# A change to a kernel

A Trainium2 kernel in raw Bass. Each change is traced through the code before it is run; then its result is given, and at the end why.

## The inputs

From the reference program:

~~~python
kernel_name = 'mk_conv_preact_d2_conv_nchw1024_r2_dc38d5'
_drawn_inputs = setup_inputs
def setup_inputs(seed: int=0):
    np.random.seed(seed)
    _w = jnp.asarray
    def _rec_inputs():
        import jax
        import jax.numpy as jnp
        _gk = jax.random.key(seed)
        x = -0.000125 + 0.9999 * jax.random.normal(jax.random.fold_in(_gk, 1), (8, 512, 32, 32), jnp.float32)
        return x
    x = _rec_inputs()
    def _L0_conv_setup():
        import jax, jax.numpy as jnp
        import numpy as np
        CS = 5
        PAD = CS // 2
        EPS = 1e-12
        key = jax.random.key(seed)
        k1, k2, k3 = jax.random.split(key, 3)
        B, C, H, W = (8, 512, 32, 32)
        OC, INC = (512, C + CS * CS)
        feature = jax.random.normal(k1, (B, C, H, W), dtype=jnp.float32)
        conv_w = jax.random.normal(k2, (OC, INC), dtype=jnp.float32) * 0.02
        conv_b = jax.random.normal(k3, (OC,), dtype=jnp.float32) * 0.02
        return {'feature': feature, 'conv_w': conv_w, 'conv_b': conv_b}
    _L0_conv_all = _L0_conv_setup()
    _L0_conv_in = {k: v for k, v in _L0_conv_all.items() if k in ('conv_w', 'conv_b')}
    del _L0_conv_all
    def _L1_conv_setup():
        import jax, jax.numpy as jnp
        import numpy as np
        K = 5
        PAD = K // 2
        EPS = 1e-12
        key = jax.random.key(seed)
        k1, k2, k3 = jax.random.split(key, 3)
        b, c, h, w = (8, 512, 32, 32)
        out_ch = 512
        feature = jax.random.normal(k1, (b, c, h, w), dtype=jnp.float32)
        conv_w = jax.random.normal(k2, (out_ch, c + K * K), dtype=jnp.float32) * 0.02
        conv_b = jax.random.normal(k3, (out_ch,), dtype=jnp.float32) * 0.02
        return {'feature': feature, 'conv_w': conv_w, 'conv_b': conv_b}
    _L1_conv_all = _L1_conv_setup()
    _L1_conv_in = {k: v for k, v in _L1_conv_all.items() if k in ('conv_w', 'conv_b')}
    del _L1_conv_all
    return {'x': x, 'L0_conv_conv_w': _L0_conv_in['conv_w'], 'L0_conv_conv_b': _L0_conv_in['conv_b'], 'L1_conv_conv_w': _L1_conv_in['conv_w'], 'L1_conv_conv_b': _L1_conv_in['conv_b']}
def setup_inputs(seed=0):
    import zlib
    import numpy as np
    out = dict(_drawn_inputs(seed))
    spreads = {}
    factors = {'L0_conv_conv_b': 4.569, 'L1_conv_conv_b': 4.788}
    for name, (base, spread) in spreads.items():
        noise = np.random.default_rng([zlib.crc32(name.encode()), seed]).standard_normal(out[name].shape)
        drawn = base * np.exp(spread * noise) if base else spread * noise
        out[name] = jnp.asarray(drawn.astype(out[name].dtype))
    for name, factor in factors.items():
        out[name] = (out[name] * factor).astype(out[name].dtype)
    return out
~~~

## The kernel

This version passes the check below. Parts that the changes do not touch are left out, as marked.

~~~python
from contextlib import ExitStack
import concourse.bass as bass
from concourse import mybir
ALU = mybir.AluOpType
ACT = mybir.ActivationFunctionType
AX = mybir.AxisListType
F32 = mybir.dt.float32
F16 = mybir.dt.float16
I32 = mybir.dt.int32
P = 128
HALF = 512
BATCHES, LAYERS = 8, 2
UNITS = BATCHES * LAYERS
LEAD = 2
RING = 4
V_SCALE = 256.0
W_SCALE = 1024.0
def unit_layer(u):
    if u <= LEAD:
        return 0
    return 1 if u % 2 or u > UNITS - LEAD - 2 else 0
def unit_batch(u):
    if u <= LEAD:
        return u
    if unit_layer(u) == 0:
        return (u + LEAD) // 2
    return (u - LEAD - 1) // 2 if u < UNITS - LEAD else u - BATCHES
ORDER = [(unit_layer(u), unit_batch(u)) for u in range(UNITS)]
assert sorted(ORDER) == [(l, b) for l in range(LAYERS) for b in range(BATCHES)]
def build(nc, x, w0, b0, w1, b1, out):
    B, C, HI, WI = x.shape
    PIX = HI * WI
    KT = C // P
    CI = w0.shape[1]
    S = 5
    R = S // 2
    NS = S * S
    GROUP = C // 32
    ROWS = P // WI
    BLOCKS = PIX // P
    BAND = (ROWS + 2 * R) * WI
    PAIRS = BLOCKS // 2
    REACH = 2 * R * WI + S
    CENTRE = R * WI + R
    SPAN = HALF // WI
    PW = WI + 2 * R
    PSZ = PW * (HI + 2 * R)
    BACK = 64
    NROWS = BACK + NS + 1
    MIR = (HI - 1) * PW + WI
    GPAD = 64
    GSZ = GPAD + BLOCKS * P * BAND + GPAD
    GROUPS = 2 * KT
    BN = 6
# ... lines 55 to 57 left out
    x_v = x.rearrange("b (t p) h w -> b p t (h w)", p=P)
    out_v = out.rearrange("b (t p) h w -> b p t (h w)", p=P)
    ctx = ExitStack()
    with ctx:
        def sb(name, shape, dt):
            return ctx.enter_context(nc.sbuf_tensor(name, shape, dt))
        def ps(name, shape, dt):
            return ctx.enter_context(nc.psum_tensor(name, shape, dt))
        def sem(name):
            return ctx.enter_context(nc.semaphore(name))
        band_dram = nc.dram_tensor("band_dram", (2, GSZ), F32)
        rows_dram = nc.dram_tensor("rows_dram", (2, (NS + 1) * PSZ), F32)
        xs = sb("xs", [P, RING, KT, PIX], F32)
        opnd = sb("opnd", [P, RING, 2, KT, PIX], F16)
        wh = sb("wh", [P, LAYERS, KT, C], F16)
        whh = sb("whh", [P, LAYERS, KT, C], F16)
        wl = sb("wl", [P, LAYERS, KT, C], F16)
        wvol = sb("wvol", [P, LAYERS, C], F16)
        vol = sb("vol", [P, PIX], F16)
        v2 = sb("v2", [P, 2, PIX], F32)
        band = sb("band", [P, PAIRS, HALF], F32)
        skew = sb("skew", [P, BLOCKS, REACH], F32)
        nbr = sb("nbr", [P, BLOCKS, NROWS], F32)
        rows = sb("rows", [NROWS, PSZ], F32)
        mirror = sb("mirror", [NS, HI * PW], F32)
        rn_far = sb("rn_far", [NS, HI * PW], F32)
        rn_own = sb("rn_own", [NS, HI * PW], F32)
        corr = sb("corr", [NS, PIX], F32)
        act_out = sb("act_out", [P, 2, HALF], F32)
        ident = sb("ident", [P, P], F32)
        avg = sb("avg", [P, P], F32)
# ... lines 89 to 103 left out
        wup = sb("wup", [P, LAYERS, KT], F32)
        wdown = sb("wdown", [P, LAYERS, KT], F32)
        bias = sb("bias", [P, LAYERS, KT], F32)
        w_raw = [opnd[:, RING - LAYERS + l, :, :, :].rearrange("p a t n -> p (a t n)").bitcast(F32)
                 [:, 0:KT * CI].rearrange("p (t n) -> p t n", t=KT) for l in range(LAYERS)]
        conv_ps = ps("conv_ps", [P, 4, HALF], F32)
        gram_ps = ps("gram_ps", [P, 2, HALF], F32)
        turn_ps = ps("turn_ps", [P, 2, HALF], F32)
        const_step = sem("const_step")
        pads_out = sem("pads_out")
        w_in = [sem(f"w_in{l}") for l in range(LAYERS)]
        x_in = [[sem(f"x_in{q}_{t}") for t in range(KT)] for q in range(2)]
        x_out = [sem(f"x_out{t}") for t in range(KT)]
        w_step = sem("w_step")
        w_scaled = sem("w_scaled")
        w_turned = sem("w_turned")
        w_high = sem("w_high")
        w_half = sem("w_half")
        w_low = sem("w_low")
# ... lines 123 to 129 left out
        gram = sem("gram")
        band_sb = sem("band_sb")
# ... lines 132 to 140 left out
        corr_step = sem("corr_step")
        vol_high = sem("vol_high")
        vol_low = sem("vol_low")
        conv = sem("conv")
        relu = sem("relu")
        x_sum = sem("x_sum")
        CONSTS = 11
        BN_STEPS = KT + KT + 2
        GN_STEPS = 11
        RN_STEPS = 8
        CORR_STEPS = 3
        W_STEPS = 5
        W_HIGHS = KT + 2
        W_LOWS = KT + 1
        def wait(eng, s, value):
            if not isinstance(value, int) or value > 0:
                eng.wait_ge(s, value)
        def ring_slot(b):
            return b % RING
        def slots(eng, step):
            for k in range(-1, UNITS + 1):
                step(k, k, 0)
        def valid(u):
            return 0 <= u < UNITS
        def w_turned_at(l, n):
            return conv_ps[:, n, :] if l == 0 and n < KT else gram_ps[:, n % 2, :]
        FIRST_AT = lambda k0: 0 if k0 == 1 else 2
        V2_ON_POOL = (0, 1)
        AFFINE_AT = lambda k0: 0 if k0 > 1 else FIRST_AT(k0)
        NORM_AT = lambda k0: {0: 4, 1: 1}.get(k0, 2)
        TURN_AT = lambda k0: 5 if k0 == 0 else 4
        HOLD = 1
        W_AT = 3
        block = ctx.enter_context(nc.Block())
        @block.sync
        def _(sp):
            def load(b, slot, q):
                for t in range(KT):
                    sp.dma_start(xs[:, slot, t, :], x_v[b, :, t, :]).then_inc(x_in[q][t], 16)
            def load_weights(l):
                sp.dma_start(w_raw[l], weights[l].rearrange("(t p) c -> p t c", p=P)).then_inc(w_in[l], 16)
                with nc.allow_non_contiguous_dma(reason="512 bias values, once"):
                    sp.dma_start(bias[:, l, :], biases[l].rearrange("(t p) -> p t", p=P)).then_inc(w_in[l], 16)
            load(0, 0, 0)
            load(1, 1, 1)
            for l in range(LAYERS):
                load_weights(l)
            sp.wait_ge(const_step, CONSTS)
            for q in range(2):
                sp.dma_start(band_dram[q:q + 1, 0:GPAD], rows[0:1, 0:GPAD]).then_inc(pads_out, 16)
                sp.dma_start(band_dram[q:q + 1, GSZ - GPAD:GSZ], rows[0:1, 0:GPAD]).then_inc(pads_out, 16)
            sp.wait_ge(pads_out, 64)
            sp.wait_ge(bn_step, BN_STEPS)
            load(2, 2, 0)
            def tile_out(k, k0, i, t):
                b = unit_batch(k0 - 1) + 2 * i
                sp.wait_ge(x_sum, GROUPS * (k - 1) + 2 * t + 2)
                sp.dma_start(out_v[b, :, t, :], xs[:, ring_slot(b), t, :]).then_inc(x_out[t], 16)
            def tile_in(k, k0, i, t):
                b_0 = unit_batch(k0 - 1)
                b = b_0 + 2 * i
                if b_0 + RING < BATCHES:
                    sp.wait_ge(x_out[t], 16 * (b + 1))
                    sp.dma_start(xs[:, ring_slot(b), t, :], x_v[b + RING, :, t, :]).then_inc(x_in[b_0 % 2][t], 16)
            def band_through_dram(k, q):
                for p in range(PAIRS):
                    sp.wait_ge(band_sb, PAIRS * k + p + 1)
                    dst = bass.AP(band_dram, q * GSZ + GPAD + 2 * p * P * BAND,
                                  [[BAND, P], [P * BAND, 2], [1, BAND]])
                    sp.dma_start(dst, band[:, p, :].rearrange("p (a n) -> p a n", a=2)).then_inc(band_out, 16)
                sp.wait_ge(band_out, 16 * PAIRS * (k + 1))
                src = bass.AP(band_dram, q * GSZ + GPAD - R, [[BAND + 1, P], [P * BAND, BLOCKS], [1, REACH]])
                sp.dma_start(skew[:, :, :], src).then_inc(skew_in, 16)
# ... lines 214 to 217 left out
                             rows[BACK:NROWS, :]).then_inc(rows_out, 16)
            def views_from_dram(k, q):
                sp.wait_ge(rows_out, 16 * (k + 1))
                base = q * (NS + 1) * PSZ
                sp.dma_start(mirror[:, 0:MIR],
                             bass.AP(rows_dram, base, [[S * PSZ + 1, S], [PSZ + PW, S], [1, MIR]])
                             ).then_inc(mirror_in, 16)
# ... lines 225 to 228 left out
                             bass.AP(rows_dram, base + NS * PSZ + R * PW + R, [[0, NS], [1, MIR]])
                             ).then_inc(mirror_in, 16)
            def step(k, k0, i):
                finished = valid(k0 - 1) and unit_layer(k0 - 1) == 1
                if valid(k0):
                    band_through_dram(k, k0 % 2)
                if k0 == 0:
                    sp.wait_ge(bn_step, 2 * BN_STEPS)
                    load(3, 3, 1)
                if finished:
                    tile_out(k, k0, i, 0)
                    tile_in(k, k0, i, 0)
                    tile_out(k, k0, i, 1)
                if valid(k0):
                    rows_to_dram(k, k0 % 2)
                if finished:
                    tile_in(k, k0, i, 1)
                if valid(k0):
                    views_from_dram(k, k0 % 2)
                if finished:
                    for t in range(2, KT):
                        tile_out(k, k0, i, t)
                    for t in range(2, KT):
                        tile_in(k, k0, i, t)
            slots(sp, step)
            for t in range(KT):
                sp.wait_ge(x_out[t], 16 * BATCHES)
        @block.gpsimd
        def _(pool):
# ... lines 258 to 270 left out
            pool.memset(rows[:, :], 0.0).then_inc(const_step, 1)
            pool.memset(band[:, 0, 0:R * WI], 0.0).then_inc(const_step, 1)
            pool.memset(band[:, PAIRS - 1, HALF - R * WI:HALF], 0.0).then_inc(const_step, 1)
            pool.memset(vol[:, :], 0.0).then_inc(const_step, 1)
            pool.memset(wvol[:, :, :], 0.0).then_inc(const_step, 1)
            pool.memset(nbr[:, :, NS:BACK], 0.0).then_inc(const_step, 1)
            def scaled_weights(l):
                pool.wait_ge(w_step, W_STEPS * (l + 1))
                for m in range(KT):
                    last = pool.tensor_scalar(w_raw[l][:, m, :], w_raw[l][:, m, :], wup[:, l, m:m + 1], W_SCALE,
                                              ALU.mult, ALU.mult)
                last.then_inc(w_scaled, 1)
            def half_weights(l):
                for t in range(KT):
                    pool.wait_ge(w_high, W_HIGHS * l + t + 1)
                    pool.tensor_scalar(whh[:, l, t, :], wh[:, l, t, :], 0.5, 1.0, ALU.mult, ALU.mult
                                       ).then_inc(w_half, 1)
            def correlation(k):
                own = rows[0:NS, :].rearrange("s (h w) -> s h w", w=PW)[:, R:R + HI, R:R + WI]
                mir, far, near = (a[:, :].rearrange("s (h w) -> s h w", w=PW)[:, :, 0:WI]
                                  for a in (mirror, rn_far, rn_own))
                dst = corr[:, :].rearrange("s (h w) -> s h w", w=WI)
                pool.wait_ge(mirror_in, 48 * (k + 1))
                pool.wait_ge(rows_v, k + 1)
                pool.wait_ge(rows_a, k + 1)
                pool.tensor_tensor(mir, mir, near, ALU.mult).then_inc(corr_step, 1)
                wait(pool, vol_low, k)
                wait(pool, vol_high, 2 * k)
                pool.tensor_tensor(dst, own, far, ALU.mult).then_inc(corr_step, 1)
                pool.wait_ge(corr_step, CORR_STEPS * k + 2)
                pool.tensor_tensor(dst, dst, mir, ALU.add).then_inc(corr_step, 1)
            def double_tiles(u):
                pool.wait_ge(gn_step, GN_STEPS * (u + 1))
                for t in range(KT):
                    wait(pool, low, KT * u + t - 1)
                    pool.tensor_scalar(v2[:, t % 2, :], xs[:, ring_slot(unit_batch(u)), t, :],
                                       affine[:, 1, 0, t:t + 1], affine[:, 1, 1, t:t + 1], ALU.mult, ALU.add
                                       ).then_inc(twice, 1)
            def step(k, k0, i):
                if k0 == 0:
                    scaled_weights(0)
                if k0 + 1 in V2_ON_POOL:
                    double_tiles(k0 + 1)
                if k0 == 0:
                    half_weights(0)
                if valid(k0):
                    correlation(k)
                if k0 == 0:
                    scaled_weights(1)
                    half_weights(1)
            slots(pool, step)
        @block.tensor
        def _(pe):
# ... lines 324 to 329 left out
            def turn_weights(l, n):
                pe.wait_ge(w_scaled, l + 1)
                bank = w_turned_at(l, n)
                if l == 0 and n == KT:
                    pe.wait_ge(band_sb, PAIRS * 2)
                if l == 1:
                    pe.wait_ge(w_low, W_LOWS + max(n - 1, 0))
                for m in range(KT):
                    cols = slice(n * P, (n + 1) * P) if n < KT else slice(C, CI)
                    last = pe.transpose(bank[0:cols.stop - cols.start, m * P:(m + 1) * P],
                                        w_raw[l][:, m, cols], ident[:, :])
                last.then_inc(w_turned, 1)
            def channels(u, slot, l, g):
                m, n = g // 2, g % 2
                wait(pe, relu, GROUPS * u + g - 3)
                for t in range(KT):
                    for w, part in ((wh, 0), (wl, 0), (whh, 1)):
                        pe.matmul(conv_ps[:, g % 4, :], w[:, l, t, m * P:(m + 1) * P],
                                  opnd[:, slot, part, t, n * HALF:(n + 1) * HALF],
                                  start=(t == 0 and w is wh), stop=False)
            def volume(l, g):
                m, n = g // 2, g % 2
                pe.matmul(conv_ps[:, g % 4, :], wvol[0:96, l, m * P:(m + 1) * P],
                          vol[0:96, n * HALF:(n + 1) * HALF], start=False, stop=True).then_inc(conv, 1)
            def step(k, k0, i):
                if valid(k0):
                    slot = k0 % RING
                    pe.wait_ge(high, KT * (k + 1))
                    pe.wait_ge(low, KT * (k + 1))
                    if k0 == 2:
                        pe.wait_ge(w_low, W_LOWS * LAYERS)
                    for p in range(PAIRS):
                        wait(pe, band_sb, PAIRS * k + p - 1)
                        for j in range(2 * p, 2 * p + 2):
# ... lines 364 to 371 left out
                                                     start=(t == 0 and part == 0),
                                                     stop=(t == KT - 1 and part == 1))
                        last.then_inc(gram, 1)
                u0 = k0 - 1
                if valid(u0):
                    u = k - 1
                    l = unit_layer(u0)
                    slot = u0 % RING
                for g in range(GROUPS):
                    if valid(k0 + 1) and g == (1 if k0 == 1 else 2):
                        average(k + 1)
                    if k0 == 0 and g == 3:
                        for n in range(KT):
                            turn_weights(0, n)
                    if k0 == 1 and g == 1:
                        turn_weights(0, KT)
                    if k0 == 1 and g >= W_AT:
                        turn_weights(1, g - W_AT)
                    if valid(k0) and g == TURN_AT(k0):
                        pe.wait_ge(rn_step, RN_STEPS * (k + 1))
# ... lines 392 to 394 left out
                            last = pe.transpose(turn_ps[0:NROWS, j * P // HALF, j * P % HALF:j * P % HALF + P],
                                                nbr[:, j, :], ident[:, :])
                        last.then_inc(turned, 1)
                    if not valid(u0):
                        continue
                    if u0 in (0, LEAD + 1) and g == 0:
                        pe.wait_ge(w_half, KT * (l + 1))
                        pe.wait_ge(w_low, W_LOWS * l + KT)
                    channels(u, slot, l, g)
                    hold = 3 if u0 == UNITS - 1 else HOLD
                    if u0 in (0, LEAD + 1) and g == hold:
                        pe.wait_ge(w_low, W_LOWS * (l + 1))
                    if g == hold:
                        pe.wait_ge(vol_high, 2 * (u + 1))
                        pe.wait_ge(vol_low, u + 1)
                        for h in range(hold):
                            volume(l, h)
                    if g >= hold:
                        volume(l, g)
            slots(pe, step)
        @block.scalar
        def _(act):
            act.wait_ge(const_step, CONSTS)
            act.activation(carrier[:, 8:9], ident[:, 0:1], ACT.Sqrt)
            def high_weights(l, n):
                act.wait_ge(w_turned, (KT + 1) * l + n + 1)
                if n < KT:
                    act.activation(wh[:, l, n, :], w_turned_at(l, n), ACT.Copy).then_inc(w_high, 1)
                    return
                for at in (0, 32):
                    act.activation(wvol[at:at + NS, l, :], w_turned_at(l, n)[0:NS, :], ACT.Copy
                                   ).then_inc(w_high, 1)
            def norm_tile(u, u0, i, t):
                xt = xs[:, ring_slot(unit_batch(u0) + 2 * i), t, :]
                act.activation(opnd[:, u0 % RING, 0, t, :], xt, ACT.Identity, bias=affine[:, 0, 1, t:t + 1],
                               scale=affine[:, 0, 0, t:t + 1]).then_inc(high, 1)
            def volume_high(u):
                act.wait_ge(corr_step, CORR_STEPS * (u + 1))
                wait(act, conv, GROUPS * u)
                for at in (0, 64):
                    act.activation(vol[at:at + NS, :], corr[:, :], ACT.Copy, scale=V_SCALE / 2
                                   ).then_inc(vol_high, 1)
            def step(k, k0, i):
                u0, u = k0 - 1, k - 1
                for p in range(PAIRS):
                    if valid(k0):
                        act.wait_ge(gram, PAIRS * k + p + 1)
                        if p == 0:
                            wait(act, band_out, 16 * PAIRS * k)
                        a = R * WI if p == 0 else 0
                        z = HALF - (R * WI if p == PAIRS - 1 else 0)
                        act.activation(band[:, p, a:z], gram_ps[:, p % 2, a:z], ACT.Copy).then_inc(band_sb, 1)
                if valid(u0):
                    volume_high(u)
                if k0 == 1:
                    high_weights(0, KT)
                for g in range(GROUPS):
                    if k0 == 1 and g >= W_AT:
                        high_weights(1, g - W_AT)
                    if g == FIRST_AT(k0) and valid(k0 + 1):
                        act.wait_ge(gn_step, GN_STEPS * (k + 1) + 4)
# ... lines 456 to 460 left out
                    if 0 <= t < KT and valid(k0 + 1):
                        if t == 0:
                            act.wait_ge(gn_step, GN_STEPS * (k + 2))
                        if k0 in (1, 2):
                            act.wait_ge(w_turned, (KT + 1) * k0)
                        norm_tile(k + 1, k0 + 1, i, t)
                    if k0 == 0 and g == 7:
                        for n in range(KT):
                            high_weights(0, n)
                    if g == TURN_AT(k0) and valid(k0):
                        act.wait_ge(turned, k + 1)
# ... lines 472 to 485 left out
        def _(dve):
            dve.wait_ge(const_step, CONSTS)
            def carry_dve(at):
                dve.memset(carrier[:, at:at + 1], 0.0)
            def unit_stats(k, k0, i):
                u, u0 = k + 1, k0 + 1
                b_0 = unit_batch(u0)
                slot = ring_slot(b_0 + 2 * i)
                base = BN_STEPS * u
                if unit_layer(u0) == 1:
                    wait(dve, x_sum, GROUPS * (u - 2))
                    if not isinstance(u, int):
                        carry_dve(KT)
                for t in range(KT):
                    if unit_layer(u0) == 0:
                        dve.wait_ge(x_in[b_0 % 2][t], 16 * (b_0 // 2 + 1 + i))
                        if not isinstance(u, int):
                            carry_dve(t)
                    for h in range(2):
                        last = dve.bn_stats(stats[:, t, h, :], xs[:, slot, t, h * HALF:(h + 1) * HALF])
                    last.then_inc(bn_step, 1)
                if k0 >= 0:
                    dve.wait_ge(group_avg, u)
                wait(dve, bn_step, base + KT)
                if not isinstance(u, int):
                    carry_dve(KT + 1)
                for t in range(KT):
                    dve.bn_aggr(mv[:, t, :], stats[:, t, :, :].rearrange("p h s -> p (h s)")).then_inc(bn_step, 1)
                dve.wait_ge(bn_step, base + 2 * KT)
                dve.tensor_tensor(gtmp[:, :], mv[:, :, 0], mv[:, :, 0], ALU.mult).then_inc(bn_step, 1)
                dve.wait_ge(bn_step, base + 2 * KT + 1)
                dve.tensor_tensor(mv[:, :, 1], mv[:, :, 1], gtmp[:, :], ALU.add).then_inc(bn_step, 1)
                if valid(k0 - 1):
                    volume_low(k)
            def unit_affine(k, k0):
                u = k + 1
                base = GN_STEPS * u
# ... lines 523 to 548 left out
            def low_tile(k, k0, i, t):
                u, slot = k + 1, (k0 + 1) % RING
                dve.wait_ge(gn_step, GN_STEPS * (k + 2))
                if k0 + 1 not in V2_ON_POOL:
                    wait(dve, low, KT * u + t - 1)
                    dve.tensor_scalar(v2[:, t % 2, :], xs[:, ring_slot(unit_batch(k0 + 1) + 2 * i), t, :],
                                      affine[:, 1, 0, t:t + 1], affine[:, 1, 1, t:t + 1], ALU.mult, ALU.add
                                      ).then_inc(twice, 1)
                dve.wait_ge(high, KT * u + t + 1)
                dve.wait_ge(twice, KT * u + t + 1)
                dve.scalar_tensor_tensor(out=opnd[:, slot, 1, t, :], in0=opnd[:, slot, 0, t, :], scalar=-2.0,
                                         in1=v2[:, t % 2, :], op0=ALU.mult, op1=ALU.add).then_inc(low, 1)
            def volume_low(k):
                u = k - 1
                dve.wait_ge(vol_high, 2 * u + 1)
                dve.scalar_tensor_tensor(out=vol[32:32 + NS, :], in0=corr[:, :], scalar=V_SCALE / 2,
                                         in1=vol[0:NS, :], op0=ALU.mult, op1=ALU.subtract).then_inc(vol_low, 1)
            def norms(k):
                base = RN_STEPS * k
                dve.wait_ge(skew_in, 16 * (k + 1))
# ... lines 569 to 614 left out
            def low_weights(l, n):
                if n < KT:
                    dve.wait_ge(w_high, W_HIGHS * l + n + 1)
                    dve.tensor_tensor(wl[:, l, n, :], w_turned_at(l, n), wh[:, l, n, :], ALU.subtract
                                      ).then_inc(w_low, 1)
                    return
                dve.wait_ge(w_high, W_HIGHS * (l + 1))
                dve.tensor_tensor(wvol[64:64 + NS, l, :], w_turned_at(l, n)[0:NS, :], wvol[0:NS, l, :],
                                  ALU.subtract).then_inc(w_low, 1)
            def step(k, k0, i):
                u0, u = k0 - 1, k - 1
                if valid(k0 + 1):
                    unit_stats(k, k0, i)
                elif valid(u0):
                    volume_low(k)
                if k0 == 0:
                    scale_weights(0)
                if k0 == 1:
                    low_weights(0, KT)
                for g in range(GROUPS):
                    if k0 == 1 and g >= W_AT:
                        low_weights(1, g - W_AT)
                    if g == AFFINE_AT(k0) and valid(k0 + 1):
                        unit_affine(k, k0)
# ... lines 639 to 644 left out
                    if 0 <= t < KT and valid(k0 + 1):
                        low_tile(k, k0, i, t)
                    if k0 == 0 and g == 7:
                        for n in range(KT):
                            low_weights(0, n)
                        scale_weights(1)
                    if k0 != 0 and g == TURN_AT(k0) and valid(k0):
                        first_rows(k)
                    if valid(u0):
                        m, n = g // 2, g % 2
                        xt = xs[:, ring_slot(unit_batch(u0) + 2 * i), m, n * HALF:(n + 1) * HALF]
                        dve.wait_ge(relu, GROUPS * u + g + 1)
                        dve.tensor_tensor(xt, xt, act_out[:, g % 2, :], ALU.add).then_inc(x_sum, 1)
            slots(dve, step)
_INS = ['x', 'L0_conv_conv_w', 'L0_conv_conv_b', 'L1_conv_conv_w', 'L1_conv_conv_b']
def kernel(**inputs):
    import numpy as _np
    import concourse.bacc as _bacc
    from concourse import mybir as _mybir
    from concourse.bass_utils import run_bass_kernel_spmd as _run
    nc = _bacc.Bacc("TRN2", target_bir_lowering=False, num_devices=1)
    arrays, args = {}, []
    for name in _INS:
        a = _np.ascontiguousarray(inputs[name])
        arrays[f"in_{name}_dram"] = a
        args.append(nc.dram_tensor(f"in_{name}_dram", a.shape, _mybir.dt.from_np(a.dtype), kind="ExternalInput").ap())
    x = arrays["in_x_dram"]
    out = nc.dram_tensor("out_0_dram", x.shape, _mybir.dt.from_np(x.dtype), kind="ExternalOutput").ap()
# ... lines 673 to 676 left out
~~~

## The check

Each version is built for the chip and then run in the instruction-level simulator with its race detector on. The run must end, and the outputs must be finite and agree with the reference within bounds. A version can fail by a data race, a semaphore race, a deadlock, NaN or inf, wrong values, a read of memory that it has not written, or a refusal by the build. The simulator fills memory that was never written with NaN and refuses most reads of bytes that still belong to an earlier tile.

## Change 1, to the kernel above

~~~diff
--- before.py
+++ after.py
@@ -11,20 +11,16 @@
 HALF = 512
 BATCHES, LAYERS = 8, 2
 UNITS = BATCHES * LAYERS
-LEAD = 2
+TEAM = 4
+LAG = 2
 RING = 4
+XRING = 5
 V_SCALE = 256.0
 W_SCALE = 1024.0
 def unit_layer(u):
-    if u <= LEAD:
-        return 0
-    return 1 if u % 2 or u > UNITS - LEAD - 2 else 0
+    return u // TEAM % LAYERS
 def unit_batch(u):
-    if u <= LEAD:
-        return u
-    if unit_layer(u) == 0:
-        return (u + LEAD) // 2
-    return (u - LEAD - 1) // 2 if u < UNITS - LEAD else u - BATCHES
+    return u // (LAYERS * TEAM) * TEAM + u % TEAM
 ORDER = [(unit_layer(u), unit_batch(u)) for u in range(UNITS)]
 assert sorted(ORDER) == [(l, b) for l in range(LAYERS) for b in range(BATCHES)]
 def build(nc, x, w0, b0, w1, b1, out):
@@ -45,7 +41,7 @@
     SPAN = HALF // WI
     PW = WI + 2 * R
     PSZ = PW * (HI + 2 * R)
-    BACK = 64
+    BACK = 32
     NROWS = BACK + NS + 1
     MIR = (HI - 1) * PW + WI
     GPAD = 64
@@ -67,13 +63,13 @@
             return ctx.enter_context(nc.semaphore(name))
         band_dram = nc.dram_tensor("band_dram", (2, GSZ), F32)
         rows_dram = nc.dram_tensor("rows_dram", (2, (NS + 1) * PSZ), F32)
-        xs = sb("xs", [P, RING, KT, PIX], F32)
+        xs = sb("xs", [P, XRING, KT, PIX], F32)
         opnd = sb("opnd", [P, RING, 2, KT, PIX], F16)
         wh = sb("wh", [P, LAYERS, KT, C], F16)
         whh = sb("whh", [P, LAYERS, KT, C], F16)
         wl = sb("wl", [P, LAYERS, KT, C], F16)
         wvol = sb("wvol", [P, LAYERS, C], F16)
-        vol = sb("vol", [P, PIX], F16)
+        vol = sb("vol", [P, 2, PIX], F16)
         v2 = sb("v2", [P, 2, PIX], F32)
         band = sb("band", [P, PAIRS, HALF], F32)
         skew = sb("skew", [P, BLOCKS, REACH], F32)
@@ -82,7 +78,6 @@
         mirror = sb("mirror", [NS, HI * PW], F32)
         rn_far = sb("rn_far", [NS, HI * PW], F32)
         rn_own = sb("rn_own", [NS, HI * PW], F32)
-        corr = sb("corr", [NS, PIX], F32)
         act_out = sb("act_out", [P, 2, HALF], F32)
         ident = sb("ident", [P, P], F32)
         avg = sb("avg", [P, P], F32)
@@ -104,15 +99,16 @@
         wup = sb("wup", [P, LAYERS, KT], F32)
         wdown = sb("wdown", [P, LAYERS, KT], F32)
         bias = sb("bias", [P, LAYERS, KT], F32)
-        w_raw = [opnd[:, RING - LAYERS + l, :, :, :].rearrange("p a t n -> p (a t n)").bitcast(F32)
-                 [:, 0:KT * CI].rearrange("p (t n) -> p t n", t=KT) for l in range(LAYERS)]
+        w_raw = [a[:, 0:KT * CI].rearrange("p (t n) -> p t n", t=KT) for a in (
+            opnd[:, RING - 1, :, :, :].rearrange("p a t n -> p (a t n)").bitcast(F32),
+            xs[:, XRING - 1, :, :].rearrange("p t n -> p (t n)"))]
         conv_ps = ps("conv_ps", [P, 4, HALF], F32)
         gram_ps = ps("gram_ps", [P, 2, HALF], F32)
         turn_ps = ps("turn_ps", [P, 2, HALF], F32)
         const_step = sem("const_step")
         pads_out = sem("pads_out")
         w_in = [sem(f"w_in{l}") for l in range(LAYERS)]
-        x_in = [[sem(f"x_in{q}_{t}") for t in range(KT)] for q in range(2)]
+        x_in = [[sem(f"x_in{q}_{t}") for t in range(KT)] for q in range(XRING)]
         x_out = [sem(f"x_out{t}") for t in range(KT)]
         w_step = sem("w_step")
         w_scaled = sem("w_scaled")
@@ -156,12 +152,16 @@
             if not isinstance(value, int) or value > 0:
                 eng.wait_ge(s, value)
         def ring_slot(b):
-            return b % RING
+            return b % XRING
         def slots(eng, step):
-            for k in range(-1, UNITS + 1):
+            for k in range(-1, UNITS + LAG):
                 step(k, k, 0)
         def valid(u):
             return 0 <= u < UNITS
+        def corr():
+            return rn_far[:, :].rearrange("s (h w) -> s h w", w=PW)[:, :, 0:WI]
+        def image(a):
+            return a.rearrange("p (h w) -> p h w", w=WI)
         def w_turned_at(l, n):
             return conv_ps[:, n, :] if l == 0 and n < KT else gram_ps[:, n % 2, :]
         FIRST_AT = lambda k0: 0 if k0 == 1 else 2
@@ -171,18 +171,19 @@
         TURN_AT = lambda k0: 5 if k0 == 0 else 4
         HOLD = 1
         W_AT = 3
+        W1_SLOT = 3
         block = ctx.enter_context(nc.Block())
         @block.sync
         def _(sp):
-            def load(b, slot, q):
+            def load(b):
                 for t in range(KT):
-                    sp.dma_start(xs[:, slot, t, :], x_v[b, :, t, :]).then_inc(x_in[q][t], 16)
+                    sp.dma_start(xs[:, ring_slot(b), t, :], x_v[b, :, t, :]).then_inc(x_in[ring_slot(b)][t], 16)
             def load_weights(l):
                 sp.dma_start(w_raw[l], weights[l].rearrange("(t p) c -> p t c", p=P)).then_inc(w_in[l], 16)
                 with nc.allow_non_contiguous_dma(reason="512 bias values, once"):
                     sp.dma_start(bias[:, l, :], biases[l].rearrange("(t p) -> p t", p=P)).then_inc(w_in[l], 16)
-            load(0, 0, 0)
-            load(1, 1, 1)
+            load(0)
+            load(1)
             for l in range(LAYERS):
                 load_weights(l)
             sp.wait_ge(const_step, CONSTS)
@@ -191,17 +192,16 @@
                 sp.dma_start(band_dram[q:q + 1, GSZ - GPAD:GSZ], rows[0:1, 0:GPAD]).then_inc(pads_out, 16)
             sp.wait_ge(pads_out, 64)
             sp.wait_ge(bn_step, BN_STEPS)
-            load(2, 2, 0)
-            def tile_out(k, k0, i, t):
-                b = unit_batch(k0 - 1) + 2 * i
-                sp.wait_ge(x_sum, GROUPS * (k - 1) + 2 * t + 2)
+            load(2)
+            def tile_out(u, t):
+                b = unit_batch(u)
+                sp.wait_ge(x_sum, GROUPS * u + 2 * t + 2)
                 sp.dma_start(out_v[b, :, t, :], xs[:, ring_slot(b), t, :]).then_inc(x_out[t], 16)
-            def tile_in(k, k0, i, t):
-                b_0 = unit_batch(k0 - 1)
-                b = b_0 + 2 * i
-                if b_0 + RING < BATCHES:
-                    sp.wait_ge(x_out[t], 16 * (b + 1))
-                    sp.dma_start(xs[:, ring_slot(b), t, :], x_v[b + RING, :, t, :]).then_inc(x_in[b_0 % 2][t], 16)
+            def tile_in(u, t):
+                b = unit_batch(u) + XRING
+                if b < BATCHES:
+                    sp.wait_ge(x_out[t], 16 * (b - XRING + 1))
+                    sp.dma_start(xs[:, ring_slot(b), t, :], x_v[b, :, t, :]).then_inc(x_in[ring_slot(b)][t], 16)
             def band_through_dram(k, q):
                 for p in range(PAIRS):
                     sp.wait_ge(band_sb, PAIRS * k + p + 1)
@@ -218,6 +218,8 @@
                              rows[BACK:NROWS, :]).then_inc(rows_out, 16)
             def views_from_dram(k, q):
                 sp.wait_ge(rows_out, 16 * (k + 1))
+                wait(sp, vol_high, 2 * k)
+                wait(sp, vol_low, k)
                 base = q * (NS + 1) * PSZ
                 sp.dma_start(mirror[:, 0:MIR],
                              bass.AP(rows_dram, base, [[S * PSZ + 1, S], [PSZ + PW, S], [1, MIR]])
@@ -229,27 +231,29 @@
                              bass.AP(rows_dram, base + NS * PSZ + R * PW + R, [[0, NS], [1, MIR]])
                              ).then_inc(mirror_in, 16)
             def step(k, k0, i):
-                finished = valid(k0 - 1) and unit_layer(k0 - 1) == 1
+                u = k0 - LAG
+                finished = valid(u) and unit_layer(u) == 1
+                left = valid(u - 1) and unit_layer(u - 1) == 1
                 if valid(k0):
                     band_through_dram(k, k0 % 2)
                 if k0 == 0:
                     sp.wait_ge(bn_step, 2 * BN_STEPS)
-                    load(3, 3, 1)
+                    load(3)
+                if k0 == TEAM:
+                    sp.wait_ge(w_turned, LAYERS * (KT + 1))
+                    load(4)
+                if left:
+                    for t in range(KT):
+                        tile_in(u - 1, t)
                 if finished:
-                    tile_out(k, k0, i, 0)
-                    tile_in(k, k0, i, 0)
-                    tile_out(k, k0, i, 1)
+                    tile_out(u, 0)
+                    tile_out(u, 1)
                 if valid(k0):
                     rows_to_dram(k, k0 % 2)
-                if finished:
-                    tile_in(k, k0, i, 1)
-                if valid(k0):
                     views_from_dram(k, k0 % 2)
                 if finished:
                     for t in range(2, KT):
-                        tile_out(k, k0, i, t)
-                    for t in range(2, KT):
-                        tile_in(k, k0, i, t)
+                        tile_out(u, t)
             slots(sp, step)
             for t in range(KT):
                 sp.wait_ge(x_out[t], 16 * BATCHES)
@@ -271,7 +275,7 @@
             pool.memset(rows[:, :], 0.0).then_inc(const_step, 1)
             pool.memset(band[:, 0, 0:R * WI], 0.0).then_inc(const_step, 1)
             pool.memset(band[:, PAIRS - 1, HALF - R * WI:HALF], 0.0).then_inc(const_step, 1)
-            pool.memset(vol[:, :], 0.0).then_inc(const_step, 1)
+            pool.memset(vol[:, :, :], 0.0).then_inc(const_step, 1)
             pool.memset(wvol[:, :, :], 0.0).then_inc(const_step, 1)
             pool.memset(nbr[:, :, NS:BACK], 0.0).then_inc(const_step, 1)
             def scaled_weights(l):
@@ -289,16 +293,13 @@
                 own = rows[0:NS, :].rearrange("s (h w) -> s h w", w=PW)[:, R:R + HI, R:R + WI]
                 mir, far, near = (a[:, :].rearrange("s (h w) -> s h w", w=PW)[:, :, 0:WI]
                                   for a in (mirror, rn_far, rn_own))
-                dst = corr[:, :].rearrange("s (h w) -> s h w", w=WI)
                 pool.wait_ge(mirror_in, 48 * (k + 1))
                 pool.wait_ge(rows_v, k + 1)
                 pool.wait_ge(rows_a, k + 1)
                 pool.tensor_tensor(mir, mir, near, ALU.mult).then_inc(corr_step, 1)
-                wait(pool, vol_low, k)
-                wait(pool, vol_high, 2 * k)
-                pool.tensor_tensor(dst, own, far, ALU.mult).then_inc(corr_step, 1)
+                pool.tensor_tensor(far, own, far, ALU.mult).then_inc(corr_step, 1)
                 pool.wait_ge(corr_step, CORR_STEPS * k + 2)
-                pool.tensor_tensor(dst, dst, mir, ALU.add).then_inc(corr_step, 1)
+                pool.tensor_tensor(far, far, mir, ALU.add).then_inc(corr_step, 1)
             def double_tiles(u):
                 pool.wait_ge(gn_step, GN_STEPS * (u + 1))
                 for t in range(KT):
@@ -313,11 +314,12 @@
                     double_tiles(k0 + 1)
                 if k0 == 0:
                     half_weights(0)
+                if k0 == W1_SLOT:
+                    half_weights(1)
                 if valid(k0):
                     correlation(k)
-                if k0 == 0:
+                if k0 == W1_SLOT - 1:
                     scaled_weights(1)
-                    half_weights(1)
             slots(pool, step)
         @block.tensor
         def _(pe):
@@ -331,8 +333,9 @@
                 pe.wait_ge(w_scaled, l + 1)
                 bank = w_turned_at(l, n)
                 if l == 0 and n == KT:
-                    pe.wait_ge(band_sb, PAIRS * 2)
+                    pe.wait_ge(band_sb, PAIRS)
                 if l == 1:
+                    pe.wait_ge(band_sb, PAIRS * (W1_SLOT + 1))
                     pe.wait_ge(w_low, W_LOWS + max(n - 1, 0))
                 for m in range(KT):
                     cols = slice(n * P, (n + 1) * P) if n < KT else slice(C, CI)
@@ -347,17 +350,17 @@
                         pe.matmul(conv_ps[:, g % 4, :], w[:, l, t, m * P:(m + 1) * P],
                                   opnd[:, slot, part, t, n * HALF:(n + 1) * HALF],
                                   start=(t == 0 and w is wh), stop=False)
-            def volume(l, g):
+            def volume(u, l, g):
                 m, n = g // 2, g % 2
                 pe.matmul(conv_ps[:, g % 4, :], wvol[0:96, l, m * P:(m + 1) * P],
-                          vol[0:96, n * HALF:(n + 1) * HALF], start=False, stop=True).then_inc(conv, 1)
+                          vol[0:96, u % 2, n * HALF:(n + 1) * HALF], start=False, stop=True).then_inc(conv, 1)
             def step(k, k0, i):
                 if valid(k0):
                     slot = k0 % RING
                     pe.wait_ge(high, KT * (k + 1))
                     pe.wait_ge(low, KT * (k + 1))
-                    if k0 == 2:
-                        pe.wait_ge(w_low, W_LOWS * LAYERS)
+                    if k0 in (1, W1_SLOT + 1):
+                        pe.wait_ge(w_low, W_LOWS * (1 if k0 == 1 else LAYERS))
                     for p in range(PAIRS):
                         wait(pe, band_sb, PAIRS * k + p - 1)
                         for j in range(2 * p, 2 * p + 2):
@@ -372,20 +375,22 @@
                                                      start=(t == 0 and part == 0),
                                                      stop=(t == KT - 1 and part == 1))
                         last.then_inc(gram, 1)
-                u0 = k0 - 1
-                if valid(u0):
-                    u = k - 1
-                    l = unit_layer(u0)
-                    slot = u0 % RING
+                u = k0 - LAG
+                if valid(u):
+                    l = unit_layer(u)
+                    slot = u % RING
                 for g in range(GROUPS):
-                    if valid(k0 + 1) and g == (1 if k0 == 1 else 2):
+                    if valid(k0 + 1) and g == 2:
                         average(k + 1)
                     if k0 == 0 and g == 3:
-                        for n in range(KT):
+                        for n in range(KT + 1):
                             turn_weights(0, n)
-                    if k0 == 1 and g == 1:
-                        turn_weights(0, KT)
-                    if k0 == 1 and g >= W_AT:
+                    if k0 == 0 and g == 7:
+                        pe.wait_ge(w_half, KT)
+                        pe.wait_ge(w_low, KT)
+                        for h in range(4):
+                            channels(0, 0, 0, h)
+                    if k0 == W1_SLOT and g >= W_AT:
                         turn_weights(1, g - W_AT)
                     if valid(k0) and g == TURN_AT(k0):
                         pe.wait_ge(rn_step, RN_STEPS * (k + 1))
@@ -395,22 +400,19 @@
                             last = pe.transpose(turn_ps[0:NROWS, j * P // HALF, j * P % HALF:j * P % HALF + P],
                                                 nbr[:, j, :], ident[:, :])
                         last.then_inc(turned, 1)
-                    if not valid(u0):
+                    if not valid(u):
                         continue
-                    if u0 in (0, LEAD + 1) and g == 0:
-                        pe.wait_ge(w_half, KT * (l + 1))
-                        pe.wait_ge(w_low, W_LOWS * l + KT)
-                    channels(u, slot, l, g)
-                    hold = 3 if u0 == UNITS - 1 else HOLD
-                    if u0 in (0, LEAD + 1) and g == hold:
-                        pe.wait_ge(w_low, W_LOWS * (l + 1))
-                    if g == hold:
+                    if u == TEAM and g == 0:
+                        pe.wait_ge(w_half, KT * LAYERS)
+                        pe.wait_ge(w_low, W_LOWS * LAYERS)
+                    if g == 0:
                         pe.wait_ge(vol_high, 2 * (u + 1))
                         pe.wait_ge(vol_low, u + 1)
-                        for h in range(hold):
-                            volume(l, h)
-                    if g >= hold:
-                        volume(l, g)
+                    if u == 0 and g == 0:
+                        pe.wait_ge(w_low, W_LOWS)
+                    if u > 0 or g >= 4:
+                        channels(u, slot, l, g)
+                    volume(u, l, g)
             slots(pe, step)
         @block.scalar
         def _(act):
@@ -425,17 +427,17 @@
                     act.activation(wvol[at:at + NS, l, :], w_turned_at(l, n)[0:NS, :], ACT.Copy
                                    ).then_inc(w_high, 1)
             def norm_tile(u, u0, i, t):
-                xt = xs[:, ring_slot(unit_batch(u0) + 2 * i), t, :]
+                xt = xs[:, ring_slot(unit_batch(u0)), t, :]
                 act.activation(opnd[:, u0 % RING, 0, t, :], xt, ACT.Identity, bias=affine[:, 0, 1, t:t + 1],
                                scale=affine[:, 0, 0, t:t + 1]).then_inc(high, 1)
             def volume_high(u):
                 act.wait_ge(corr_step, CORR_STEPS * (u + 1))
-                wait(act, conv, GROUPS * u)
+                wait(act, conv, GROUPS * (u - 1))
                 for at in (0, 64):
-                    act.activation(vol[at:at + NS, :], corr[:, :], ACT.Copy, scale=V_SCALE / 2
+                    act.activation(image(vol[at:at + NS, u % 2, :]), corr(), ACT.Copy, scale=V_SCALE / 2
                                    ).then_inc(vol_high, 1)
             def step(k, k0, i):
-                u0, u = k0 - 1, k - 1
+                u0 = u = k0 - LAG
                 for p in range(PAIRS):
                     if valid(k0):
                         act.wait_ge(gram, PAIRS * k + p + 1)
@@ -444,12 +446,10 @@
                         a = R * WI if p == 0 else 0
                         z = HALF - (R * WI if p == PAIRS - 1 else 0)
                         act.activation(band[:, p, a:z], gram_ps[:, p % 2, a:z], ACT.Copy).then_inc(band_sb, 1)
-                if valid(u0):
-                    volume_high(u)
-                if k0 == 1:
-                    high_weights(0, KT)
+                if valid(k0 - 1):
+                    volume_high(k0 - 1)
                 for g in range(GROUPS):
-                    if k0 == 1 and g >= W_AT:
+                    if k0 == W1_SLOT and g >= W_AT:
                         high_weights(1, g - W_AT)
                     if g == FIRST_AT(k0) and valid(k0 + 1):
                         act.wait_ge(gn_step, GN_STEPS * (k + 1) + 4)
@@ -461,11 +461,11 @@
                     if 0 <= t < KT and valid(k0 + 1):
                         if t == 0:
                             act.wait_ge(gn_step, GN_STEPS * (k + 2))
-                        if k0 in (1, 2):
-                            act.wait_ge(w_turned, (KT + 1) * k0)
+                        if k0 + 1 == RING - 1:
+                            act.wait_ge(w_turned, KT + 1)
                         norm_tile(k + 1, k0 + 1, i, t)
                     if k0 == 0 and g == 7:
-                        for n in range(KT):
+                        for n in range(KT + 1):
                             high_weights(0, n)
                     if g == TURN_AT(k0) and valid(k0):
                         act.wait_ge(turned, k + 1)
@@ -490,25 +490,19 @@
             def unit_stats(k, k0, i):
                 u, u0 = k + 1, k0 + 1
                 b_0 = unit_batch(u0)
-                slot = ring_slot(b_0 + 2 * i)
+                slot = ring_slot(b_0)
                 base = BN_STEPS * u
                 if unit_layer(u0) == 1:
-                    wait(dve, x_sum, GROUPS * (u - 2))
-                    if not isinstance(u, int):
-                        carry_dve(KT)
+                    wait(dve, x_sum, GROUPS * (u - TEAM + 1))
                 for t in range(KT):
                     if unit_layer(u0) == 0:
-                        dve.wait_ge(x_in[b_0 % 2][t], 16 * (b_0 // 2 + 1 + i))
-                        if not isinstance(u, int):
-                            carry_dve(t)
+                        dve.wait_ge(x_in[slot][t], 16 * (b_0 // XRING + 1))
                     for h in range(2):
                         last = dve.bn_stats(stats[:, t, h, :], xs[:, slot, t, h * HALF:(h + 1) * HALF])
                     last.then_inc(bn_step, 1)
                 if k0 >= 0:
                     dve.wait_ge(group_avg, u)
                 wait(dve, bn_step, base + KT)
-                if not isinstance(u, int):
-                    carry_dve(KT + 1)
                 for t in range(KT):
                     dve.bn_aggr(mv[:, t, :], stats[:, t, :, :].rearrange("p h s -> p (h s)")).then_inc(bn_step, 1)
                 dve.wait_ge(bn_step, base + 2 * KT)
@@ -516,7 +510,7 @@
                 dve.wait_ge(bn_step, base + 2 * KT + 1)
                 dve.tensor_tensor(mv[:, :, 1], mv[:, :, 1], gtmp[:, :], ALU.add).then_inc(bn_step, 1)
                 if valid(k0 - 1):
-                    volume_low(k)
+                    volume_low(k0 - 1)
             def unit_affine(k, k0):
                 u = k + 1
                 base = GN_STEPS * u
@@ -551,18 +545,17 @@
                 dve.wait_ge(gn_step, GN_STEPS * (k + 2))
                 if k0 + 1 not in V2_ON_POOL:
                     wait(dve, low, KT * u + t - 1)
-                    dve.tensor_scalar(v2[:, t % 2, :], xs[:, ring_slot(unit_batch(k0 + 1) + 2 * i), t, :],
+                    dve.tensor_scalar(v2[:, t % 2, :], xs[:, ring_slot(unit_batch(k0 + 1)), t, :],
                                       affine[:, 1, 0, t:t + 1], affine[:, 1, 1, t:t + 1], ALU.mult, ALU.add
                                       ).then_inc(twice, 1)
                 dve.wait_ge(high, KT * u + t + 1)
                 dve.wait_ge(twice, KT * u + t + 1)
                 dve.scalar_tensor_tensor(out=opnd[:, slot, 1, t, :], in0=opnd[:, slot, 0, t, :], scalar=-2.0,
                                          in1=v2[:, t % 2, :], op0=ALU.mult, op1=ALU.add).then_inc(low, 1)
-            def volume_low(k):
-                u = k - 1
+            def volume_low(u):
                 dve.wait_ge(vol_high, 2 * u + 1)
-                dve.scalar_tensor_tensor(out=vol[32:32 + NS, :], in0=corr[:, :], scalar=V_SCALE / 2,
-                                         in1=vol[0:NS, :], op0=ALU.mult, op1=ALU.subtract).then_inc(vol_low, 1)
+                dve.scalar_tensor_tensor(out=image(vol[32:32 + NS, u % 2, :]), in0=corr(), scalar=V_SCALE / 2,
+                                         in1=image(vol[0:NS, u % 2, :]), op0=ALU.mult, op1=ALU.subtract).then_inc(vol_low, 1)
             def norms(k):
                 base = RN_STEPS * k
                 dve.wait_ge(skew_in, 16 * (k + 1))
@@ -622,17 +615,17 @@
                 dve.tensor_tensor(wvol[64:64 + NS, l, :], w_turned_at(l, n)[0:NS, :], wvol[0:NS, l, :],
                                   ALU.subtract).then_inc(w_low, 1)
             def step(k, k0, i):
-                u0, u = k0 - 1, k - 1
+                u0 = u = k0 - LAG
                 if valid(k0 + 1):
                     unit_stats(k, k0, i)
-                elif valid(u0):
-                    volume_low(k)
+                elif valid(k0 - 1):
+                    volume_low(k0 - 1)
                 if k0 == 0:
                     scale_weights(0)
-                if k0 == 1:
-                    low_weights(0, KT)
+                if k0 == W1_SLOT - 1:
+                    scale_weights(1)
                 for g in range(GROUPS):
-                    if k0 == 1 and g >= W_AT:
+                    if k0 == W1_SLOT and g >= W_AT:
                         low_weights(1, g - W_AT)
                     if g == AFFINE_AT(k0) and valid(k0 + 1):
                         unit_affine(k, k0)
@@ -645,14 +638,13 @@
                     if 0 <= t < KT and valid(k0 + 1):
                         low_tile(k, k0, i, t)
                     if k0 == 0 and g == 7:
-                        for n in range(KT):
+                        for n in range(KT + 1):
                             low_weights(0, n)
-                        scale_weights(1)
                     if k0 != 0 and g == TURN_AT(k0) and valid(k0):
                         first_rows(k)
                     if valid(u0):
                         m, n = g // 2, g % 2
-                        xt = xs[:, ring_slot(unit_batch(u0) + 2 * i), m, n * HALF:(n + 1) * HALF]
+                        xt = xs[:, ring_slot(unit_batch(u0)), m, n * HALF:(n + 1) * HALF]
                         dve.wait_ge(relu, GROUPS * u + g + 1)
                         dve.tensor_tensor(xt, xt, act_out[:, g % 2, :], ALU.add).then_inc(x_sum, 1)
             slots(dve, step)
@@ -662,7 +654,7 @@
     import concourse.bacc as _bacc
     from concourse import mybir as _mybir
     from concourse.bass_utils import run_bass_kernel_spmd as _run
-    nc = _bacc.Bacc("TRN2", target_bir_lowering=False, num_devices=1)
+    nc = _bacc.Bacc("TRN2", target_bir_lowering=False, num_devices=1, dynamic_dma_scratch_size=1024)
     arrays, args = {}, []
     for name in _INS:
         a = _np.ascontiguousarray(inputs[name])
~~~

### Trace

1. The diff in order.
   - Schedule: `TEAM = 4`, `LAG = 2`, `XRING = 5`, and new `unit_layer` and `unit_batch`.
   - `BACK` goes from 64 to 32.
   - `xs` has five slots, `vol` has two, and `corr` is removed in favour of a view of `rn_far`.
   - `w_raw[1]` moves to `xs` slot 4, and `x_in` becomes one semaphore set per slot.
   - `slots` runs k from -1 to 17.
   - SP: loads, tile_out and tile_in are re-timed, and `rn_far` gets a guard.
   - Pool: layer-1 weights move to steps 2 and 3, and correlation runs in place.
   - PE: layer-0 weights all turn in step 0, `channels(0,0,0,h)` is issued early, conv lags by 2, and average sits at g == 2.
   - ACT and DVE: the matching moves.
   - The DMA scratch size becomes 1024.

2. Order. Units 0..3 are layer 0, batches 0..3. Units 4..7 are layer 1 of the same batches. Unit 8 gives 8//8*4+0 = batch 4, and unit 15 gives layer 1, batch 7. The sorted assert holds.

3. Does SBUF fit? In bytes per partition: xs 81920, opnd 65536, three weight buffers 24576, wvol 2048, vol 4096, v2 8192, band 8192, skew 8*133*4 = 4256, nbr 8*58*4 = 1856, rows 5184, mirror, rn_far and rn_own 13824, act_out 4096, ident and avg 1024. The total is 224800. The old printed total was 224800-16384-2048+4096+1024 = 211488. The Trainium skill's SBUF page gives 224 KiB active less 16 KiB of descriptor scratch, 212992, so the unprinted buffers took at most 1504. The new total is at most 226304, against 229376-1024 = 228352. It fits if the argument shrinks the scratch as its name says. All printed DMAs are issued by SP, so the Pool ring is not needed by them.

4. `BACK = 32`: `rows[32:58]` and `turn_ps` rows 32..57 start on a quadrant and stay in it. Rows 0..24 are in quadrant 0. The memset `nbr[:, :, 25:32]` fills the gap read by the transpose. neighbours, first_rows and rows_to_dram are partly unprinted.

5. Weights, layer 0. DVE scales in step 0, Pool posts `w_scaled` 1, and PE turns n = 0..3 into conv_ps banks 0..3. n = 4 goes to gram_ps bank 0 after `band_sb` 4, when every unit 0 gram bank has been copied out. Unit 1's gram overwrites bank 0: is it read by then? `w_low` 5 is waited for at k0 == 1, and the fifth low waits for all six `w_high`. Closed.

6. Early channels at step 0, g == 7 overwrite conv_ps banks 0..3. `w_half` 4 implies `w_high` 4, and `w_low` 4 covers the DVE readers. Their producers do not wait on this point: ACT reaches g == 7 after the unit 0 turn at g == 5, and Pool runs half_weights before correlation(0). The accumulation groups stay open until step 2. Step 1 prints no conv_ps write. Volume uses `start=False` on bits still set, so it adds. At step 2, g 0..3 skip channels, and `channels(4)` waits relu 1, which follows volume(0). No double use of a bank appears.

7. Does average touch those banks? Its body is unprinted. Its move from g 1 to g 2 in step 1 cannot stall DVE: PE has no valid conv unit there (u = -1), so nothing on PE ahead of average at g 2 waits for DVE's affine at g 0.

8. Weights, layer 1. DVE scales at step 2, Pool scales after correlation(2), and PE turns at step 3, g 3..7. `band_sb` 16 means unit 3's gram banks are free. n = 2 waits `w_low` 6, so bank 0 was consumed by ACT and DVE; n = 4 waits 8, which includes n = 2. Gram 4 waits `w_low` 10. Pool's half_weights(1) stands before correlation(3) and needs `w_high` up to ACT g 6, while ACT needs correlation(3) only at step 4. There is no cycle.

9. Raw weights and reuse. `w_raw[0]` lies in opnd slot 3. Unit 3's norm_tile runs at k0 = 2 and waits `w_turned` 5. `w_raw[1]` needs 2148 of slot 4's 4096 fp32. `load(4)` waits `w_turned` 10, posted in PE step 3, and SP reaches it in step 4. The Pool and DVE accesses precede those transposes through `w_scaled`.

10. Opnd ring: unit 4 writes slot 0 in step 3. Unit 0's last matmul was issued in PE step 2, and average(4) follows it. The tensor-engine page says matmuls complete in program order, and ACT waits gn_step derived from that average. Unit 15 over unit 11 follows the same distances.

11. xs ring and counts. Unit 4's stats at step 3 wait x_sum 8, posted by DVE in step 2. Unit 12's wait is 72, units 0..8, with unit 8 summed in step 10 before stats in step 11. Batch 5 loads at step 7 after `x_out` 16, when only unit 4's output was issued. Batch 6 waits 32 at step 8 with two issued; batch 7 waits 48 at step 9 with three. No later DMA can meet those counts. Stats for batch 5 come at step 8 with `x_in[0]` 32; batch 4 uses `x_in[4]` 16. Final `x_out` is 128.

12. `rn_far` as corr. At step k SP waits vol_high 2k and vol_low k before rewriting mirror, rn_far and rn_own, so both readers of unit k-1 finished. Those readers run early in ACT and DVE step k and need no correlation later than k-1, which needs views k-1. No cycle. Pool's in-place product uses equal addresses and partitions. The final add waits `corr_step` 3k+2, and ACT waits 3(u+1). The view excludes columns 32..35, and its last element is 31*36+31 = 1147, inside MIR = 1148.

13. Two-slot `vol`: volume_high(u) waits conv 8(u-1), finishing unit u-2, the last user of that slot. For u = 2 it is conv 8, produced in PE step 2 before ACT step 3 asks. DVE's write at 32 follows vol_high 2u+1, so it inherits that order. PE waits vol_high and vol_low for u. Gap rows 25..31, 57..63 and 89..95 are zeroed in both slots by the memset. Both DVE inputs start at partition 0, and the shapes [25,32,32] match.

14. Tail. At k = 16 ACT runs volume_high(15) and DVE takes the elif for volume_low(15); at k = 15 it takes 14. At k = 17 PE, ACT and DVE process unit 15 and SP stores it. tile_out(u,1) in a step needs x_sum from DVE g ≤ 3, before first_rows at g 4. DVE's norms at g 2 need only skew, issued earlier by SP. No circular wait.

15. Weighing. No printed line shows a fault. Riskiest is the conv_ps group opened in step 0 and closed in step 2, held by the `w_half`/`w_low` waits and the skipped channels; next is the `rn_far` rewrite, closed by the vol waits in views_from_dram. The remaining doubt is in the unprinted relu and average bodies and the narrow space margin. The forecast is a pass.

Verdict before the run: it passes the check (chance of passing: 82 in 100).

### Result

The version passed the check.

## Why change 1 passed

A near version failed with a data race:

~~~text
PsumBankConflict: PSUM bank conflict (core 0): PE WRITE(gram_ps) and the earlier Activation READ(gram_ps) both use PSUM bank 4, partitions 0-31, and nothing orders them: the earlier instruction is Activation instruction #60 and engine PE is only synchronized with Activation instructions through #59.
Prior Instruction I-3982 : ACT Activation wait:S[gram]>=15 out=[dt.float32@band_set+1024:[[2048, 128], [1, 512]]] in=[dt.float32@gram_ps_set:[[1024, 128], [1, 512]], 0, 1, 0] func=ActivationFunctionType.Copy  update:S[band_sb]++1
[cut]
~~~

From that version to this one:

~~~diff
--- before.py
+++ after.py
@@ -336,4 +336,5 @@
                     pe.wait_ge(band_sb, PAIRS)
                 if l == 1:
+                    pe.wait_ge(band_sb, PAIRS * (W1_SLOT + 1))
                     pe.wait_ge(w_low, W_LOWS + max(n - 1, 0))
                 for m in range(KT):
~~~

The easiest place to break is step 3, g == 3. There `turn_weights(1, 0)` writes `gram_ps[:, 0, :]`, which unit 3's gram also uses and ACT must first copy out. PE's gram loop waits only for `PAIRS * k + p - 1`, at most 14 at k = 3. `w_low` 5 has been met since step 1. The printed `relu` waits for unit 1 at g 0..2 ask for at most 7, met by unit 0. So the copies of p = 2 and p = 3 are unordered with the transposes. `pe.wait_ge(band_sb, PAIRS * (W1_SLOT + 1))`, that is 16, covers both.

The near version lacks only this line. Its message names an ACT read with `S[gram]>=15` (12 + 2 + 1: k = 3, p = 2), output at `band_set+1024` and bank 4, which is gram_ps bank 0 after the four conv_ps banks. The PE write is likely the n = 0 transpose, since the message gives it no id. In the starting kernel, `pe.wait_ge(band_sb, PAIRS * 2)` at step 1, g == 1 covered the layer-1 turns from g == 3 on. The change lowered that wait to `PAIRS` and moved the turns. The rule, that two engines on one bank and quadrant must be ordered, stands in the message and on the Trainium skill's PSUM page.

On a chip. No chip run of this version is shown, and a pass in the simulator leaves that open.

The trace in hindsight. Step 8 decided it: "`band_sb` 16 means unit 3's gram banks are free" is the line that the near version lacks, though step 15 ranked the conv_ps group and the `rn_far` rewrite as riskier. Step 3 has one slip: "The old printed total was ... 211488" leaves out the printed wup, wdown and bias, 96 bytes together, so the total is 211584 and the unprinted buffers took at most 1408, not "at most 1504". Its bound of 226304 for the new version stands. The pass settles the doubt about space, and those about the unprinted relu and average bodies for the simulator only. Step 4 left first_rows and rows_to_dram open, step 7 rested on the unprinted body of average, and step 3 on what the scratch argument does.

To carry over. When a PSUM bank's reuse is moved to a later step, recount for that step the wait that covers the last copies out of it: a loop that waits two copies behind leaves the final two uncovered.
